# LoRA-adapted linear layer, then a masked S4D convolution with residual

A Trainium2 kernel in raw Bass, and a series of changes to it. Each change is traced through the code, then its result is given.

In a first phase the kernel loops over batch groups: the tensor engine accumulates the base linear layer (`base`) and the per-sample adapters (`adapters_up`, fed by `adapters_down` through two further banks) in four PSUM banks, and the vector engine adds bias and input and writes `x1_sb`, which goes to DRAM. Operands are split by the scalar and vector engines into F32R high and low parts, and three products replace each full-precision product in the base layer and the convolution (the adapters form all four). The S4D filter is computed in chunks of eight heads during this phase and stored to `k_d`. In a second phase `t_raw` is loaded from `k_d` as Toeplitz blocks, four heads at a time, and per head it is reversed, split into `t_hi` and `t_lo`, multiplied with `u_hi` and `u_lo`, masked, and added to the residual `u_raw` by the gpsimd engine, or for the last head by the vector engine. Five engine streams run in parallel, ordered only by explicit semaphores, and many second-phase buffers are placed over first-phase bytes.

## The inputs

The reference program's inputs, by name, type and shape:

~~~text
x: float32 [128, 64, 1024]
itok_B_6_15: int32 [128]
itok_B_78_3631: int32 [128]
L0_cond_base_weight: float32 [1024, 1024]
L0_cond_base_bias: float32 [1024]
L0_cond_lora_A_w: float32 [32, 16, 1024]
L0_cond_lora_B_w: float32 [32, 1024, 16]
L1_cond_log_dt: float32 [64]
L1_cond_C: float32 [64, 64, 2]
L1_cond_log_A_real: float32 [64, 64]
L1_cond_A_imag: float32 [64, 64]
L1_cond_D: float32 [64]
~~~

## The kernel

This version passes the check below.

~~~python
import math
import concourse.bass as bass
from concourse import mybir
F32 = mybir.dt.float32
F32R = mybir.dt.float32r
BF16 = mybir.dt.bfloat16
I32 = mybir.dt.int32
ALU = mybir.AluOpType
ACT = mybir.ActivationFunctionType
P = 128
BANK = 512
TWO_PI_1 = 6.28125
TWO_PI_2 = math.floor((2 * math.pi - TWO_PI_1) * 2 ** 20) / 2 ** 20
TWO_PI_3 = 2 * math.pi - TWO_PI_1 - TWO_PI_2
LN2_1 = 0.693359375
LN2_2 = math.log(2) - LN2_1
ROUNDER = 1.5 * 2 ** 23
PI_BELOW = 3.1415925
def lora_s4d_kernel(nc, x_t, ids, lengths, w_t, bias_t, lora_a, lora_b, log_dt, c_re, c_im,
                    log_a_re, a_im, d_skip, out):
    n_groups = x_t.shape[0]
    NT = w_t.shape[0]
    L = NT * P
    n_adapters, rank, _ = lora_b.shape
    batch = ids.shape[1]
    G = batch // n_groups
    GH = G // 2
    heads = log_dt.shape[1]
    N = heads * G
    NH = N // 2
    R2 = GH * rank
    n_state = log_a_re.shape[0]
    assert 2 * R2 == P and N == BANK and 2 * n_state == P and L == 1024
    K_LOW = 32
    K_HIGH = L // K_LOW
    CH = 8
    n_chunks = heads // CH
    KPAD = P
    KROW = KPAD + L
    HQ = 4
    O_BANKS = 4
    x1_d = nc.dram_tensor("x1_scratch", [2 * n_groups, P, heads * NT * GH], F32, kind="Internal").ap()
    k_d = nc.dram_tensor("filter_scratch", [heads, KROW], F32, kind="Internal").ap()
    cursor = [((nc.sbuf_base + 63) // 64) * 64]
    def place(name, shape, dt, at=None):
        size = 2 if dt is BF16 else 4
        for n in shape[1:]:
            size *= n
        where = cursor[0] if at is None else at
        if at is None:
            cursor[0] = (where + size + 63) // 64 * 64
        assert where + size <= nc.sbuf_usable_end, (name, where + size)
        return nc.alloc_sbuf_tensor_at(name, shape, dt, offset=where)
    ids_sb = place("ids_sb", [1, batch], I32)
    bias_sb = place("bias_sb", [P, NT], F32)
    len_i = place("len_i", [P, batch], I32)
    len_f = place("len_f", [P, batch], F32)
    l_of = place("l_of", [P, NT], F32)
    mask = place("mask", [P, NT, batch], BF16)
    d_sb = place("d_sb", [1, heads], F32)
    zeros = place("zeros", [heads, KPAD], F32)
    kg_at = cursor[0]
    tiny_names = ["ldt", "lar", "aim", "cre", "cim", "dt", "ea", "xr", "yi", "th", "em1", "turns",
                  "red", "sn", "s2", "cm1", "cs", "nr", "ni", "inv", "t1", "t2", "qr", "qi", "ctr",
                  "cti", "p_cos", "p_sin"]
    tiny = {n: place("k_" + n, [P, heads], F32) for n in tiny_names}
    pow2_i = place("pow2_i", [P, heads], I32)
    low_k = place("low_k", [P, K_LOW], F32)
    high_k = place("high_k", [P, K_HIGH], F32)
    kg = {n: place("kg_" + n, [P, CH, K_LOW], F32)
          for n in ["ang", "arg_hi", "arg_lo", "turns", "sn", "s2", "cs", "mag_hi", "mag_lo",
                    "g", "f", "tmp"]}
    k_sb = place("k_sb", [K_HIGH, CH, K_LOW], F32)
    cursor[0] = max(cursor[0], kg_at + HQ * L * 4)
    w_at = cursor[0]
    w_hi = place("w_hi", [P, NT, NT, P], F32R)
    w_lo = place("w_lo", [P, NT, NT, P], F32R)
    x_raw_at = cursor[0]
    x_raw = [place(f"x_raw{i}", [P, NT, N], F32) for i in range(2)]
    x_split_at = cursor[0]
    x_hi = place("x_hi", [P, NT, N], F32R)
    x_lo = place("x_lo", [P, NT, N], F32R)
    x1_sb = place("x1_sb", [P, 2, heads, NT, GH], F32)
    a_raw = place("a_raw", [P, G, NT, rank], F32)
    a_st = place("a_st", [P, NT, 2, 2, R2], F32R)
    b_raw = place("b_raw", [R2, 2, NT, P], F32)
    b_st = place("b_st", [P, 2, NT, P], F32R)
    own = place("own", [R2, 2, heads, GH], BF16)
    h_low = place("h_low", [R2, N], F32)
    h_own = place("h_own", [R2, N], F32)
    hh = place("hh", [P, N], F32R)
    hl = place("hl", [P, N], F32R)
    W_RAW = 4
    w_raw = [place(f"w_raw{i}", [P, NT, P], F32, at=x_raw_at + NT * N * 4 + i * NT * P * 4)
             for i in range(W_RAW)]
    u_raw = [place(f"u_raw{i}", [P, 2 * n_groups, HQ, NT, GH], F32, at=x_raw_at + i * NT * N * 4) for i in range(2)]
    cursor[0] = w_at
    t_hi, t_lo, u_hi, u_lo = [], [], [], []
    for i in range(2):
        t_hi.append(place(f"t_hi{i}", [P, NT, P], F32R))
        t_lo.append(place(f"t_lo{i}", [P, NT, P], F32R))
        u_hi.append(place(f"u_hi{i}", [P, NT + 1, batch], F32R))
        u_lo.append(place(f"u_lo{i}", [P, NT + 1, batch], F32R))
        if i == 0:
            w_tiles_under_head0 = -(-(cursor[0] - w_at) // (NT * P * 4))
    t_raw = [place("t_raw0", [P, HQ, NT, P], F32, at=kg_at), place("t_raw1", [P, HQ, NT, P], F32)]
    assert cursor[0] <= x_raw_at
    cursor[0] = x_split_at
    OUT_BUFS = 3
    y_sb = [place(f"y_sb{i}", [P, NT, batch], F32) for i in range(2)]
    out_sb = [place(f"out_sb{i}", [P, NT, batch], F32) for i in range(OUT_BUFS)]
    acc = nc.alloc_psum_tensor("acc", [P, 8, BANK], F32)
    H_BANK = O_BANKS
    K_BANK = O_BANKS + 2
    sem = nc.alloc_semaphore
    ld_x = [sem(f"ld_x{i}") for i in range(2)]
    X0_PARTS = 4
    ld_x0 = [sem(f"ld_x0_{i}") for i in range(X0_PARTS)]
    W0_PARTS = 2
    ld_w0 = [sem(f"ld_w0_{i}") for i in range(W0_PARTS)]
    ld_w = [sem(f"ld_w{i}") for i in range(W_RAW)]
    ld_ids, ld_bias, ld_len, ld_k = sem("ld_ids"), sem("ld_bias"), sem("ld_len"), sem("ld_k")
    ld_a, ld_b = sem("ld_a"), sem("ld_b")
    ld_u = [sem(f"ld_u{i}") for i in range(2)]
    ld_t = [sem(f"ld_t{i}") for i in range(2)]
    st_x1, st_k, st_pad = sem("st_x1"), sem("st_k"), sem("st_pad")
    st_last = sem("st_last")
    st_out = [sem(f"st_out{i}") for i in range(OUT_BUFS)]
    c_whi, c_xhi, c_ahi, c_bhi, c_hhi, c_uhi, c_thi = (sem("c_" + n) for n in
                                                      ["whi", "xhi", "ahi", "bhi", "hhi", "uhi", "thi"])
    c_wlo, c_xlo, c_alo, c_blo, c_hlo, c_ulo, c_tlo = (sem("c_" + n) for n in
                                                      ["wlo", "xlo", "alo", "blo", "hlo", "ulo", "tlo"])
    c_last = sem("c_last")
    c_w0hi, c_w0lo = sem("c_w0hi"), sem("c_w0lo")
    c_hlow, c_uhi_early = sem("c_hlow"), sem("c_uhi_early")
    c_hown, c_x1, c_y, c_mask, c_zero = sem("c_hown"), sem("c_x1"), sem("c_y"), sem("c_mask"), sem("c_zero")
    p_iota, p_own, p_out = sem("p_iota"), sem("p_own"), sem("p_out")
    m_h, m_xfree, m_o, m_k, m_y = sem("m_h"), sem("m_xfree"), sem("m_o"), sem("m_k"), sem("m_y")
    f_args, f_funcs, f_factors, f_taken = sem("f_args"), sem("f_funcs"), sem("f_factors"), sem("f_taken")
    v_chain = sem("v_chain")
    def r32(ap):
        return ap.bitcast(F32)
    def reversed_cols(t):
        return t[:, :, ::-1]
    LAST = n_groups - 1
    def y_bank(h):
        return (O_BANKS + 2 * h) % 8
    def w_loaded(t):
        return 16 * (t // W_RAW + (t % W_RAW > 0))
    def a_part(half, part):
        return a_st[:, :, half, part, :].rearrange("p t (g r) -> p g t r", r=rank)
    def u_part(parts, h, g0, g1):
        return parts[h % 2][:, 1:, g0 * G:g1 * G].rearrange("p t (g b) -> p t g b", b=GH)
    def u_source(h, g0, g1):
        return u_raw[h // HQ % 2][:, 2 * g0:2 * g1, h % HQ, :, :].rearrange("p g t b -> p t g b")
    def x1_source(h):
        return x1_sb[:, :, h, :, :].rearrange("p a t b -> p t a b")
    def u_loaded(q):
        return 16 * (q // 2 + 1 + (q % 2 == 0))
    def products(hi_lo_weights, hi_lo_moving):
        (whi, wlo), (mhi, mlo) = hi_lo_weights, hi_lo_moving
        return [(whi, mhi), (whi, mlo), (wlo, mhi)]
    FUNCS_PRE, FUNCS_CHUNK = 3, 6
    with nc.Block() as block:
        @block.sync
        def _(sp):
            def load_x(g):
                sp.dma_start(x_raw[g % 2][:, :, :].rearrange("p t n -> p (t n)"), x_t[g]).then_inc(ld_x[g % 2], 16)
            def load_x0(part):
                w = NT // X0_PARTS
                sp.dma_start(x_raw[0][:, part * w:(part + 1) * w, :].rearrange("p t n -> p (t n)"),
                             x_t[0, :, part * w * N:(part + 1) * w * N]).then_inc(ld_x0[part], 16)
            def adapter_of(g, i):
                b = g * G + i
                row = sp.value_load(ids_sb[0:1, b:b + 1], min_val=0, max_val=n_adapters - 1)
                return bass.DynSlice(row, 1)
            def load_a(g, i, row):
                sp.dma_start(a_raw[:, i, :, :].rearrange("p t r -> p (t r)"),
                             lora_a[row, :, :].rearrange("a p n -> (a p) n")).then_inc(ld_a, 16)
            def load_b(g, i, row):
                half, j = divmod(i, GH)
                sp.dma_start(b_raw[j * rank:(j + 1) * rank, half, :, :].rearrange("p t n -> p (t n)"),
                             lora_b[row, :, :].rearrange("a r n -> (a r) n")).then_inc(ld_b, 16)
            def load_adapters(g):
                sp.wait_ge(c_alo, 2 * g)
                sp.wait_ge(c_blo, g)
                for i in range(G):
                    row = adapter_of(g, i)
                    load_a(g, i, row)
                    load_b(g, i, row)
            def load_w(t):
                if t >= W_RAW:
                    if t == W_RAW:
                        sp.wait_ge(c_w0lo, W0_PARTS)
                    else:
                        sp.wait_ge(c_wlo, t - W_RAW)
                sp.dma_start(w_raw[t % W_RAW][:, :, :].rearrange("p t n -> p (t n)"), w_t[t])\
                  .then_inc(ld_w[t % W_RAW], 16)
            def load_t(q):
                if q >= 2:
                    sp.wait_ge(c_tlo, HQ * (q - 1))
                src = bass.AP(k_d.tensor, q * HQ * KROW + KPAD - (P - 1), [[1, P], [KROW, HQ], [1, L]])
                sp.dma_start(t_raw[q % 2][:, :, :, :].rearrange("p h t n -> p h (t n)"), src).then_inc(ld_t[q % 2], 16)
            def load_u(q, g0=0, g1=n_groups):
                if q >= 2:
                    sp.wait_ge(p_out, HQ * (q - 1))
                w = HQ * NT * GH
                sp.dma_start(u_raw[q % 2][:, 2 * g0:2 * g1, :, :, :].rearrange("p g h t b -> p g (h t b)"),
                             x1_d[2 * g0:2 * g1, :, q * w:(q + 1) * w].rearrange("g p w -> p g w")).then_inc(ld_u[q % 2], 16)
            for part in range(X0_PARTS):
                if part < W0_PARTS:
                    w = NT // W0_PARTS
                    sp.dma_start(w_raw[0][:, part * w:(part + 1) * w, :].rearrange("p t n -> p (t n)"),
                                 w_t[0, :, part * w * P:(part + 1) * w * P]).then_inc(ld_w0[part], 16)
                load_x0(part)
                if part == 0:
                    sp.dma_start(ids_sb[:, :], ids).then_inc(ld_ids, 16)
            sp.wait_ge(ld_ids, 16)
            load_w(1)
            for i in range(G):
                load_a(0, i, adapter_of(0, i))
            load_w(2)
            for i in range(G):
                load_b(0, i, adapter_of(0, i))
            for t in range(3, W_RAW):
                load_w(t)
            sp.dma_start(bias_sb[:, :], bias_t).then_inc(ld_bias, 16)
            sp.dma_start(tiny["ldt"][:, :], bass.AP(log_dt.tensor, 0, [[0, P], [1, heads]])).then_inc(ld_k, 16)
            for half in range(2):
                part = slice(half * n_state, (half + 1) * n_state)
                for n, src in (("lar", log_a_re), ("aim", a_im), ("cre", c_re), ("cim", c_im)):
                    sp.dma_start(tiny[n][part, :], src).then_inc(ld_k, 16)
            sp.dma_start(d_sb[:, :], d_skip).then_inc(ld_k, 16)
            sp.dma_start(len_i[:, :], bass.AP(lengths.tensor, 0, [[0, P], [1, batch]])).then_inc(ld_len, 16)
            for t in range(W_RAW, NT):
                load_w(t)
            sp.wait_ge(c_zero, 1)
            sp.dma_start(k_d[:, 0:KPAD], zeros[:, :]).then_inc(st_pad, 16)
            sp.wait_ge(c_wlo, NT - 1)
            load_x(1)
            for g in range(n_groups):
                if g + 1 < n_groups:
                    load_adapters(g + 1)
                if 2 <= g < 2 + n_chunks:
                    c = g - 2
                    sp.wait_ge(f_taken, c + 1)
                    dst = bass.AP(k_d.tensor, c * CH * KROW + KPAD, [[K_LOW, K_HIGH], [KROW, CH], [1, K_LOW]])
                    sp.dma_start(dst, k_sb[:, :, :]).then_inc(st_k, 16)
                if g == n_groups - 1:
                    sp.wait_ge(c_x1, NT * g)
                    sp.wait_ge(st_x1, 16 * g)
                    load_u(0, 0, g)
                    sp.wait_ge(st_k, 16 * n_chunks)
                    sp.wait_ge(st_pad, 16)
                    load_t(0)
                sp.wait_ge(c_x1, NT * (g + 1))
                sp.dma_start(x1_d[2 * g:2 * g + 2].rearrange("a p w -> p a w"),
                             x1_sb[:, :, :, :, :].rearrange("p a h t b -> p a (h t b)")).then_inc(st_x1, 16)
                if g + 2 < n_groups:
                    load_x(g + 2)
            sp.wait_ge(m_o, NT * n_groups)
            load_t(1)
            sp.wait_ge(st_x1, 16 * n_groups)
            load_u(0, n_groups - 1, n_groups)
            load_u(1)
            for h in range(heads - 1):
                sp.wait_ge(p_out, h + 1)
                sp.dma_start(out[h], out_sb[h % OUT_BUFS][:, :, :].rearrange("p t b -> p (t b)"))\
                  .then_inc(st_out[h % OUT_BUFS], 16)
                q, r = divmod(h, HQ)
                if r == HQ - 1 and q + 2 < heads // HQ:
                    load_u(q + 2)
                    load_t(q + 2)
            for half in range(2):
                tiles = slice(half * NT // 2, (half + 1) * NT // 2)
                sp.wait_ge(c_last, half + 1)
                sp.dma_start(out[heads - 1, :, tiles.start * batch:tiles.stop * batch],
                             out_sb[(heads - 1) % OUT_BUFS][:, tiles, :].rearrange("p t b -> p (t b)"))\
                  .then_inc(st_last, 16)
            sp.wait_ge(st_last, 32)
            for i in range(OUT_BUFS):
                sp.wait_ge(st_out[i], 16 * len(range(i, heads - 1, OUT_BUFS)))
        @block.scalar
        def _(act):
            def copy(dst, src):
                return act.activation(dst, src, ACT.Copy)
            def split_w0(part):
                act.wait_ge(ld_w0[part], 16)
                ks = slice(part * NT // W0_PARTS, (part + 1) * NT // W0_PARTS)
                copy(w_hi[:, 0, ks, :], w_raw[0][:, ks, :]).then_inc(c_w0hi, 1)
            def split_w(t):
                act.wait_ge(ld_w[t % W_RAW], w_loaded(t))
                copy(w_hi[:, t, :, :], w_raw[t % W_RAW][:, :, :]).then_inc(c_whi, 1)
            def split_x(g, t):
                if g == 0:
                    act.wait_ge(ld_x0[t * X0_PARTS // NT], 16)
                elif t == 0:
                    act.wait_ge(ld_x[g % 2], 16 * ((g + 1) // 2))
                if g > 0:
                    act.wait_ge(m_xfree, NT * (g - 1) + t + 1)
                copy(x_hi[:, t, :], x_raw[g % 2][:, t, :]).then_inc(c_xhi, 1)
            def split_a(g):
                act.wait_ge(ld_a, 16 * G * (g + 1))
                if g > 0:
                    act.wait_ge(m_h, g)
                for half in range(2):
                    copy(a_part(half, 0), a_raw[:, half * GH:(half + 1) * GH, :, :]).then_inc(c_ahi, 1)
            def split_b(g):
                act.wait_ge(ld_b, 16 * G * (g + 1))
                if g > 0:
                    act.wait_ge(m_o, NT * g)
                copy(b_st[0:R2, :, :, :], b_raw[:, :, :, :]).then_inc(c_bhi, 1)
            def split_h(g):
                act.wait_ge(m_h, g + 1)
                copy(h_low[:, :], acc[R2:P, H_BANK + g % 2, :]).then_inc(c_hlow, 1)
                act.wait_ge(c_hown, g + 1)
                if g > 0:
                    act.wait_ge(m_o, NT * g)
                for rows in (slice(0, R2), slice(R2, P)):
                    copy(hh[rows, :], h_own[:, :]).then_inc(c_hhi, 1)
            def filter_pre():
                act.wait_ge(ld_k, 16 * 10)
                act.wait_ge(f_args, 1)
                act.activation(tiny["th"][:, :], tiny["xr"][:, :], ACT.Tanh, scale=0.5).then_inc(f_funcs, 1)
                act.wait_ge(f_args, 2)
                act.activation(tiny["sn"][:, :], tiny["red"][:, :], ACT.Sin).then_inc(f_funcs, 1)
                act.activation(tiny["s2"][:, :], tiny["red"][:, :], ACT.Sin, scale=0.5).then_inc(f_funcs, 1)
            def filter_chunk(c):
                act.wait_ge(f_args, 2 + 3 * c + 1)
                act.activation(kg["mag_hi"][:, :, :], kg["arg_hi"][:, :, :], ACT.Exp).then_inc(f_funcs, 1)
                act.activation(kg["mag_lo"][:, :, :], kg["arg_lo"][:, :, :], ACT.Exp).then_inc(f_funcs, 1)
                for i in range(2):
                    act.wait_ge(f_args, 2 + 3 * c + 2 + i)
                    act.activation(kg["sn"][:, :, :], kg["ang"][:, :, :], ACT.Sin).then_inc(f_funcs, 1)
                    act.activation(kg["s2"][:, :, :], kg["ang"][:, :, :], ACT.Sin, scale=0.5).then_inc(f_funcs, 1)
            for part in range(W0_PARTS):
                split_w0(part)
                for t in range(part * NT // 4, (part + 1) * NT // 4):
                    split_x(0, t)
            for t in range(W0_PARTS * NT // 4, NT):
                split_x(0, t)
            split_w(1)
            split_a(0)
            split_w(2)
            split_b(0)
            split_h(0)
            for t in range(3, NT):
                split_w(t)
            for g in range(n_groups):
                if g == 0:
                    filter_pre()
                if 1 <= g <= n_chunks:
                    filter_chunk(g - 1)
                if g + 1 < n_groups:
                    split_a(g + 1)
                    for t in range(NT):
                        split_x(g + 1, t)
                    split_b(g + 1)
                    split_h(g + 1)
            def free_parts(h):
                if h == 0:
                    act.wait_ge(m_o, NT * (n_groups - 1) + w_tiles_under_head0)
                elif h == 1:
                    act.wait_ge(m_o, NT * n_groups)
                else:
                    act.wait_ge(m_y, h - 1)
            def split_t(h):
                q, r = divmod(h, HQ)
                act.wait_ge(ld_t[q % 2], 16 * (q // 2 + 1))
                copy(t_hi[h % 2][:, :, :], reversed_cols(t_raw[q % 2][:, r, :, :])).then_inc(c_thi, 1)
            def split_u_early(h):
                act.wait_ge(ld_u[0], 16)
                copy(u_part(u_hi, h, 0, LAST), u_source(h, 0, LAST)).then_inc(c_uhi_early, 1)
            def split_u(h):
                q, r = divmod(h, HQ)
                if q == 0:
                    act.wait_ge(c_x1, NT * n_groups)
                    copy(u_part(u_hi, h, LAST, n_groups), x1_source(h)).then_inc(c_uhi, 1)
                else:
                    act.wait_ge(ld_u[q % 2], u_loaded(q))
                    copy(u_part(u_hi, h, 0, n_groups), u_source(h, 0, n_groups)).then_inc(c_uhi, 1)
            for h in range(heads):
                free_parts(h)
                split_t(h)
                if h < HQ:
                    split_u_early(h)
                split_u(h)
        @block.vector
        def _(dve):
            links = [0]
            def link(ins):
                links[0] += 1
                ins.then_inc(v_chain, 1)
                dve.wait_ge(v_chain, links[0])
            def minus_hi(dst, src, hi):
                return dve.tensor_tensor(dst, src, r32(hi), ALU.subtract)
            def split_w0(part):
                dve.wait_ge(c_w0hi, part + 1)
                ks = slice(part * NT // W0_PARTS, (part + 1) * NT // W0_PARTS)
                minus_hi(w_lo[:, 0, ks, :], w_raw[0][:, ks, :], w_hi[:, 0, ks, :]).then_inc(c_w0lo, 1)
            def split_w(t):
                dve.wait_ge(c_whi, t)
                minus_hi(w_lo[:, t, :, :], w_raw[t % W_RAW][:, :, :], w_hi[:, t, :, :]).then_inc(c_wlo, 1)
            def split_x(g, t):
                dve.wait_ge(c_xhi, NT * g + t + 1)
                minus_hi(x_lo[:, t, :], x_raw[g % 2][:, t, :], x_hi[:, t, :]).then_inc(c_xlo, 1)
            def split_a(g):
                for half in range(2):
                    dve.wait_ge(c_ahi, 2 * g + half + 1)
                    minus_hi(a_part(half, 1), a_raw[:, half * GH:(half + 1) * GH, :, :],
                             a_part(half, 0)).then_inc(c_alo, 1)
            def split_b(g):
                dve.wait_ge(c_bhi, g + 1)
                minus_hi(b_st[R2:P, :, :, :], b_raw[:, :, :, :], b_st[0:R2, :, :, :]).then_inc(c_blo, 1)
            def keep_own(g):
                if g == 0:
                    dve.wait_ge(p_own, 3)
                dve.wait_ge(c_hlow, g + 1)
                link(dve.tensor_tensor(h_low[:, :], acc[0:R2, H_BANK + g % 2, :], h_low[:, :], ALU.add))
                dve.tensor_tensor(h_own[:, :], h_low[:, :], own[:, :, :, :].rearrange("p a h b -> p (a h b)"),
                                  ALU.mult).then_inc(c_hown, 1)
            def split_h(g):
                dve.wait_ge(c_hhi, 2 * g + 1)
                for rows in (slice(0, R2), slice(R2, P)):
                    minus_hi(hl[rows, :], h_own[:, :], hh[0:R2, :]).then_inc(c_hlo, 1)
            def make_x1(g, t):
                if g == 0 and t == 0:
                    dve.wait_ge(ld_bias, 16)
                if g > 0 and t == 0:
                    dve.wait_ge(st_x1, 16 * g)
                dve.wait_ge(m_o, NT * g + t + 1)
                dve.scalar_tensor_tensor(
                    out=x1_sb[:, :, :, t, :].rearrange("p a h b -> p (a h) b"),
                    in0=acc[:, (NT * g + t) % O_BANKS, :].rearrange("p (c b) -> p c b", b=GH),
                    scalar=bias_sb[:, t:t + 1],
                    in1=x_raw[g % 2][:, t, :].rearrange("p (c b) -> p c b", b=GH),
                    op0=ALU.add, op1=ALU.add).then_inc(c_x1, 1)
            def make_mask():
                dve.wait_ge(ld_len, 16)
                dve.wait_ge(p_iota, 3)
                link(dve.tensor_copy(len_f[:, :], len_i[:, :]))
                for t in range(NT):
                    dve.tensor_scalar(mask[:, t, :], len_f[:, :], l_of[:, t:t + 1], None,
                                      ALU.is_gt).then_inc(c_mask, 1)
            def reduce_angle(ang, turns):
                link(dve.tensor_scalar(turns, ang, 1 / (2 * math.pi), ROUNDER, ALU.mult, ALU.add))
                link(dve.tensor_scalar(turns, turns, ROUNDER, None, ALU.subtract))
                for part in (TWO_PI_1, TWO_PI_2, TWO_PI_3):
                    link(dve.scalar_tensor_tensor(out=ang, in0=turns, scalar=-part, in1=ang,
                                                  op0=ALU.mult, op1=ALU.add))
                return dve.tensor_scalar(ang, ang, PI_BELOW, -PI_BELOW, ALU.min, ALU.max)
            k = {n: t[:, :] for n, t in tiny.items()}
            def mul(o, a, b):
                link(dve.tensor_tensor(k[o], k[a], k[b], ALU.mult))
            def filter_exponents():
                def exponential(o, v):
                    link(dve.tensor_scalar(k["t1"], k[v], 1 / math.log(2), ROUNDER, ALU.mult, ALU.add))
                    link(dve.tensor_scalar(k["t1"], k["t1"], ROUNDER, None, ALU.subtract))
                    link(dve.scalar_tensor_tensor(out=k["t2"], in0=k["t1"], scalar=-LN2_1, in1=k[v],
                                                  op0=ALU.mult, op1=ALU.add))
                    link(dve.scalar_tensor_tensor(out=k["t2"], in0=k["t1"], scalar=-LN2_2, in1=k["t2"],
                                                  op0=ALU.mult, op1=ALU.add))
                    link(dve.tensor_scalar(k["t1"], k["t1"], 127.0, -126.0 + 127.0, ALU.add, ALU.max))
                    link(dve.tensor_scalar(pow2_i[:, :], k["t1"], 254.0, 2.0 ** 23, ALU.min, ALU.mult))
                    link(dve.tensor_scalar(k[o], k["t2"], 1 / math.factorial(8), None, ALU.mult))
                    for n in range(7, 0, -1):
                        link(dve.scalar_tensor_tensor(out=k[o], in0=k[o], scalar=1 / math.factorial(n),
                                                      in1=k["t2"], op0=ALU.add, op1=ALU.mult))
                    link(dve.scalar_tensor_tensor(out=k[o], in0=k[o], scalar=1.0, in1=pow2_i[:, :].bitcast(F32),
                                                  op0=ALU.add, op1=ALU.mult))
                dve.wait_ge(ld_k, 16 * 10)
                exponential("dt", "ldt")
                exponential("ea", "lar")
                dve.scalar_tensor_tensor(out=k["xr"], in0=k["ea"], scalar=-1.0, in1=k["dt"],
                                         op0=ALU.mult, op1=ALU.mult).then_inc(f_args, 1)
                mul("yi", "aim", "dt")
                link(dve.tensor_scalar(k["red"], k["yi"], 0.0, None, ALU.add))
                reduce_angle(k["red"], k["turns"]).then_inc(f_args, 1)
            def filter_factors():
                lo_half, hi_half = slice(0, n_state), slice(n_state, P)
                dve.wait_ge(f_funcs, 1)
                link(dve.tensor_scalar(k["t1"], k["th"], -0.5, 0.5, ALU.mult, ALU.add))
                link(dve.reciprocal(k["t2"], k["t1"]))
                mul("em1", "th", "t2")
                dve.wait_ge(f_funcs, 3)
                link(dve.scalar_tensor_tensor(out=k["cm1"], in0=k["s2"], scalar=-2.0, in1=k["s2"],
                                              op0=ALU.mult, op1=ALU.mult))
                link(dve.tensor_scalar(k["cs"], k["cm1"], 1.0, None, ALU.add))
                mul("t1", "em1", "cs")
                link(dve.tensor_tensor(k["nr"], k["t1"], k["cm1"], ALU.add))
                link(dve.scalar_tensor_tensor(out=k["ni"], in0=k["em1"], scalar=1.0, in1=k["sn"],
                                              op0=ALU.add, op1=ALU.mult))
                mul("t1", "ea", "ea")
                mul("t2", "aim", "aim")
                link(dve.tensor_tensor(k["t1"], k["t1"], k["t2"], ALU.add))
                link(dve.reciprocal(k["inv"], k["t1"]))
                mul("t1", "ni", "aim")
                mul("t2", "nr", "ea")
                link(dve.tensor_tensor(k["t1"], k["t1"], k["t2"], ALU.subtract))
                mul("qr", "t1", "inv")
                mul("t1", "ni", "ea")
                mul("t2", "nr", "aim")
                link(dve.scalar_tensor_tensor(out=k["t1"], in0=k["t1"], scalar=-1.0, in1=k["t2"],
                                              op0=ALU.mult, op1=ALU.subtract))
                mul("qi", "t1", "inv")
                mul("t1", "cre", "qr")
                mul("t2", "cim", "qi")
                link(dve.tensor_tensor(k["ctr"], k["t1"], k["t2"], ALU.subtract))
                mul("t1", "cre", "qi")
                mul("t2", "cim", "qr")
                link(dve.tensor_tensor(k["cti"], k["t1"], k["t2"], ALU.add))
                for o, half, src, by in (("p_cos", lo_half, "ctr", 2.0), ("p_cos", hi_half, "cti", -2.0),
                                         ("p_sin", lo_half, "cti", -2.0), ("p_sin", hi_half, "ctr", -2.0)):
                    link(dve.tensor_scalar(tiny[o][half, :], tiny[src][half, :], by, None, ALU.mult))
            def filter_chunk(c):
                k = {n: t[:, :, :] for n, t in kg.items()}
                hs = slice(c * CH, (c + 1) * CH)
                def by_head(n):
                    return tiny[n][:, hs].unsqueeze(2).to_broadcast([P, CH, K_LOW])
                def by_power(t):
                    return t[:, :].unsqueeze(1).to_broadcast([P, CH, K_LOW])
                def power(o, n, t):
                    return dve.tensor_tensor(k[o], by_head(n), by_power(t), ALU.mult)
                def cosine():
                    link(dve.scalar_tensor_tensor(out=k["cs"], in0=k["s2"], scalar=-2.0, in1=k["s2"],
                                                  op0=ALU.mult, op1=ALU.mult))
                    link(dve.tensor_scalar(k["cs"], k["cs"], 1.0, None, ALU.add))
                funcs0 = FUNCS_PRE + FUNCS_CHUNK * c
                if c == 0:
                    dve.wait_ge(p_iota, 3)
                if c > 0:
                    dve.wait_ge(m_k, c)
                link(power("arg_hi", "xr", high_k))
                power("arg_lo", "xr", low_k).then_inc(f_args, 1)
                link(power("ang", "yi", high_k))
                reduce_angle(k["ang"], k["turns"]).then_inc(f_args, 1)
                dve.wait_ge(f_funcs, funcs0 + 4)
                cosine()
                link(dve.tensor_tensor(k["cs"], k["cs"], by_head("p_cos"), ALU.mult))
                link(dve.tensor_tensor(k["tmp"], k["sn"], by_head("p_sin"), ALU.mult))
                link(dve.tensor_tensor(k["g"], k["cs"], k["tmp"], ALU.add))
                link(dve.tensor_tensor(k["g"], k["g"], k["mag_hi"], ALU.mult))
                link(power("ang", "yi", low_k))
                reduce_angle(k["ang"], k["turns"]).then_inc(f_args, 1)
                dve.wait_ge(f_funcs, funcs0 + 6)
                cosine()
                for half, src in ((slice(0, n_state), "cs"), (slice(n_state, P), "sn")):
                    ins = dve.tensor_tensor(kg["f"][half, :, :], kg[src][half, :, :], kg["mag_lo"][half, :, :],
                                            ALU.mult)
                    if src == "cs":
                        link(ins)
                    else:
                        ins.then_inc(f_factors, 1)
            def filter_evac(c):
                dve.wait_ge(m_k, c + 1)
                if c > 0:
                    dve.wait_ge(st_k, 16 * c)
                link(dve.tensor_copy(k_sb[:, :, :].rearrange("a h b -> a (h b)"),
                                     acc[0:K_HIGH, K_BANK + c % 2, 0:CH * K_LOW]))
                first = k_sb[0:1, :, 0:1].rearrange("a h b -> a (h b)")
                dve.tensor_tensor(first, first, d_sb[0:1, c * CH:(c + 1) * CH], ALU.add).then_inc(f_taken, 1)
            def split_t(h):
                q, r = divmod(h, HQ)
                dve.wait_ge(c_thi, h + 1)
                minus_hi(t_lo[h % 2][:, :, :], reversed_cols(t_raw[q % 2][:, r, :, :]),
                         t_hi[h % 2][:, :, :]).then_inc(c_tlo, 1)
            def split_u_early(h):
                dve.wait_ge(c_uhi_early, h + 1)
                minus_hi(u_part(u_lo, h, 0, LAST), u_source(h, 0, LAST),
                         u_part(u_hi, h, 0, LAST)).then_inc(c_ulo, 1)
            def split_u(h):
                dve.wait_ge(c_uhi, h + 1)
                g0, src = (LAST, x1_source(h)) if h < HQ else (0, u_source(h, 0, n_groups))
                minus_hi(u_part(u_lo, h, g0, n_groups), src, u_part(u_hi, h, g0, n_groups)).then_inc(c_ulo, 1)
            dve.memset(zeros[:, :], 0.0).then_inc(c_zero, 1)
            for part in range(W0_PARTS):
                split_w0(part)
                for t in range(part * NT // 4, (part + 1) * NT // 4):
                    split_x(0, t)
            for t in range(W0_PARTS * NT // 4, NT):
                split_x(0, t)
            split_w(1)
            split_a(0)
            split_w(2)
            split_b(0)
            keep_own(0)
            split_h(0)
            for t in range(3, NT):
                split_w(t)
            for g in range(n_groups):
                make_x1(g, 0)
                make_x1(g, 1)
                if g == 0:
                    filter_exponents()
                if 1 <= g <= n_chunks:
                    filter_chunk(g - 1)
                if 2 <= g < 2 + n_chunks:
                    filter_evac(g - 2)
                if g == 2 + n_chunks:
                    make_mask()
                for t in range(2, NT - 2):
                    make_x1(g, t)
                    if g == 0 and t == 3:
                        filter_factors()
                if g < LAST:
                    split_a(g + 1)
                    for t in range(NT):
                        split_x(g + 1, t)
                else:
                    dve.wait_ge(m_o, NT * LAST + w_tiles_under_head0)
                    for part in (u_hi[0], u_lo[0]):
                        dve.memset(r32(part[:, 0, :]), 0.0).then_inc(c_zero, 1)
                    split_t(0)
                    split_u_early(0)
                make_x1(g, NT - 2)
                make_x1(g, NT - 1)
                if g < LAST:
                    split_b(g + 1)
                    keep_own(g + 1)
                    split_h(g + 1)
            def mask_y(h):
                dve.wait_ge(m_y, h + 1)
                if h >= 2:
                    dve.wait_ge(p_out, h - 1)
                banks = acc[:, y_bank(h):y_bank(h) + 2, :].rearrange("p k n -> p (k n)")
                dve.tensor_tensor(y_sb[h % 2][:, :, :].rearrange("p t b -> p (t b)"), banks,
                                  mask[:, :, :].rearrange("p t b -> p (t b)"), ALU.mult).then_inc(c_y, 1)
            def finish_half(half):
                h = heads - 1
                tiles = slice(half * NT // 2, (half + 1) * NT // 2)
                dve.wait_ge(m_y, h + half + 1)
                if half == 0:
                    dve.wait_ge(p_out, h - 1)
                    dve.wait_ge(st_out[h % OUT_BUFS], 16 * (h // OUT_BUFS))
                y = y_sb[h % 2][:, tiles, :]
                link(dve.tensor_tensor(y.rearrange("p t b -> p (t b)"), acc[:, y_bank(h) + half, :],
                                       mask[:, tiles, :].rearrange("p t b -> p (t b)"), ALU.mult))
                dve.tensor_tensor(out_sb[h % OUT_BUFS][:, tiles, :].rearrange("p t (g b) -> p t g b", b=GH),
                                  y.rearrange("p t (g b) -> p t g b", b=GH),
                                  u_source(h, 0, n_groups)[:, tiles, :, :], ALU.add).then_inc(c_last, 1)
            for h in range(heads):
                if h == 1:
                    dve.wait_ge(m_o, NT * n_groups)
                    for part in (u_hi[1], u_lo[1]):
                        dve.memset(r32(part[:, 0, :]), 0.0).then_inc(c_zero, 1)
                if h >= 1:
                    split_t(h)
                    if h < HQ:
                        split_u_early(h)
                split_u(h)
                if h >= 1:
                    mask_y(h - 1)
            for half in range(2):
                finish_half(half)
        @block.gpsimd
        def _(pool):
            flags = dict(allow_small_or_imprecise_dtypes=True)
            pool.iota(l_of[:, :], pattern=[[P, NT]], base=P - 1, channel_multiplier=-1, **flags).then_inc(p_iota, 1)
            pool.iota(low_k[:, :], pattern=[[1, K_LOW]], base=0, channel_multiplier=0, **flags).then_inc(p_iota, 1)
            pool.iota(high_k[:, :], pattern=[[K_LOW, K_HIGH]], base=0, channel_multiplier=0, **flags).then_inc(p_iota, 1)
            mine = own[:, :, :, :].rearrange("p a h b -> p (a h) b")
            pool.memset(mine, 1.0).then_inc(p_own, 1)
            pool.wait_ge(p_own, 1)
            pool.affine_select(out=mine, in_=mine, compare_op=ALU.is_ge, fill=0.0, base=0,
                               pattern=[[0, 2 * heads], [-rank, GH]], channel_multiplier=1).then_inc(p_own, 1)
            pool.wait_ge(p_own, 2)
            pool.affine_select(out=mine, in_=mine, compare_op=ALU.is_ge, fill=0.0, base=rank - 1,
                               pattern=[[0, 2 * heads], [rank, GH]], channel_multiplier=-1).then_inc(p_own, 1)
            for h in range(heads - 1):
                q, r = divmod(h, HQ)
                pool.wait_ge(c_y, h + 1)
                if r == 0:
                    pool.wait_ge(ld_u[q % 2], u_loaded(q))
                if h >= OUT_BUFS:
                    pool.wait_ge(st_out[h % OUT_BUFS], 16 * (h // OUT_BUFS))
                view = "p t (g b) -> p t g b"
                pool.tensor_tensor(out_sb[h % OUT_BUFS][:, :, :].rearrange(view, b=GH),
                                   y_sb[h % 2][:, :, :].rearrange(view, b=GH),
                                   u_source(h, 0, n_groups), ALU.add).then_inc(p_out, 1)
        @block.tensor
        def _(pe):
            def adapters_down(g):
                pe.wait_ge(c_alo, 2 * (g + 1))
                for half in range(2):
                    cols = slice(half * NH, (half + 1) * NH)
                    for t in range(NT):
                        for i, m in enumerate((x_hi, x_lo)):
                            mm = pe.matmul(acc[:, H_BANK + g % 2, cols],
                                           a_st[:, t, half, :, :].rearrange("p k r -> p (k r)"), m[:, t, cols],
                                           start=t == 0 and i == 0, stop=t == NT - 1 and i == 1)
                mm.then_inc(m_h, 1)
            def base(g, t):
                n = NT * g + t
                if n >= O_BANKS:
                    pe.wait_ge(c_x1, n - O_BANKS + 1)
                if g == 0 and t > 0:
                    pe.wait_ge(c_wlo, t)
                for k in range(NT):
                    if g == 0 and t == 0 and k % (NT // W0_PARTS) == 0:
                        pe.wait_ge(c_w0lo, k * W0_PARTS // NT + 1)
                    if t == 0:
                        pe.wait_ge(c_xlo, NT * g + k + 1)
                    pairs = products((w_hi[:, t, k, :], w_lo[:, t, k, :]), (x_hi[:, k, :], x_lo[:, k, :]))
                    for i, (w, m) in enumerate(pairs):
                        mm = pe.matmul(acc[:, n % O_BANKS, :], w, m, start=k == 0 and i == 0, stop=False)
                    if t == NT - 1:
                        mm.then_inc(m_xfree, 1)
            def adapters_up(g, t):
                if t == 0:
                    pe.wait_ge(c_blo, g + 1)
                    pe.wait_ge(c_hlo, 2 * (g + 1))
                    pe.wait_ge(c_hhi, 2 * (g + 1))
                for half in range(2):
                    cols = slice(half * NH, (half + 1) * NH)
                    for i, m in enumerate((hh, hl)):
                        mm = pe.matmul(acc[:, (NT * g + t) % O_BANKS, cols], b_st[:, half, t, :], m[:, cols],
                                       start=False, stop=half == 1 and i == 1)
                mm.then_inc(m_o, 1)
            def filters(c):
                pe.wait_ge(f_factors, c + 1)
                if c >= 2:
                    pe.wait_ge(f_taken, c - 1)
                for h in range(CH):
                    mm = pe.matmul(acc[0:K_HIGH, K_BANK + c % 2, h * K_LOW:(h + 1) * K_LOW],
                                   kg["g"][:, h, :], kg["f"][:, h, :], start=True, stop=True)
                mm.then_inc(m_k, 1)
            for g in range(n_groups):
                lag = 2 if g == 0 else 1
                for t in range(lag):
                    base(g, t)
                adapters_down(g)
                for t in range(lag, NT):
                    base(g, t)
                    adapters_up(g, t - lag)
                    if t == NT - 2 and 1 <= g <= n_chunks:
                        filters(g - 1)
                for t in range(NT - lag, NT):
                    adapters_up(g, t)
            HALF = NT // 2
            for h in range(heads):
                if h < 2:
                    pe.wait_ge(c_zero, 1 + 2 * (h + 1))
                if h == 2:
                    pe.wait_ge(c_x1, NT * n_groups)
                pe.wait_ge(c_tlo, h + 1)
                pe.wait_ge(c_ulo, h + 1 + min(h + 1, HQ))
                if h >= 4:
                    pe.wait_ge(c_y, h - 3)
                for half in range(2):
                    bank = acc[:, y_bank(h) + half, :]
                    blocks = range(HALF * (half + 1))
                    for d in blocks:
                        first = max(d, HALF * half)
                        end = HALF * (half + 1)
                        if end - first == 1:
                            first -= 1
                        src = slice(first - d + 1, end - d + 1)
                        cols = slice((first - HALF * half) * batch, (end - HALF * half) * batch)
                        t_pair = (t_hi[h % 2][:, d, :], t_lo[h % 2][:, d, :])
                        u_pair = (u_hi[h % 2][:, src, :], u_lo[h % 2][:, src, :])
                        for i, (w, m) in enumerate(products(t_pair, u_pair)):
                            mm = pe.matmul(bank[:, cols], w, m.rearrange("p t b -> p (t b)"),
                                           start=d == 0 and i == 0, stop=d == blocks[-1] and i == 2)
                    if half == 1 or h == heads - 1:
                        mm.then_inc(m_y, 1)
def kernel(x, itok_B_6_15, itok_B_78_3631, L0_cond_base_weight, L0_cond_base_bias, L0_cond_lora_A_w,
           L0_cond_lora_B_w, L1_cond_log_dt, L1_cond_C, L1_cond_log_A_real, L1_cond_A_imag, L1_cond_D):
    import numpy as np
    import concourse.bacc as bacc
    from concourse.bass_utils import run_bass_kernel_spmd
    x = np.asarray(x)
    batch, heads, width = x.shape
    n_adapters, rank, _ = np.shape(L0_cond_lora_A_w)
    nt = width // P
    g = P // rank
    xs = x.reshape(batch // g, 2, g // 2, heads, nt, P)[..., ::-1]
    w = np.asarray(L0_cond_base_weight).reshape(nt, P, nt, P)[:, ::-1, :, ::-1]
    la = np.asarray(L0_cond_lora_A_w).reshape(n_adapters, rank, nt, P)[..., ::-1]
    lb = np.asarray(L0_cond_lora_B_w).reshape(n_adapters, nt, P, rank)[:, :, ::-1]
    c = np.asarray(L1_cond_C)
    arrays = {
        "x_t": xs.transpose(0, 5, 4, 1, 3, 2).reshape(batch // g, P, -1),
        "ids": np.asarray(itok_B_6_15).reshape(1, -1),
        "lengths": np.asarray(itok_B_78_3631).reshape(1, -1),
        "w_t": w.transpose(0, 3, 2, 1).reshape(nt, P, -1),
        "bias_t": np.asarray(L0_cond_base_bias).reshape(nt, P)[:, ::-1].T,
        "lora_a": la.transpose(0, 3, 2, 1).reshape(n_adapters, P, -1),
        "lora_b": lb.transpose(0, 3, 1, 2).reshape(n_adapters, rank, -1),
        "log_dt": np.asarray(L1_cond_log_dt).reshape(1, -1),
        "c_re": c[..., 0].T,
        "c_im": c[..., 1].T,
        "log_a_re": np.asarray(L1_cond_log_A_real).T,
        "a_im": np.asarray(L1_cond_A_imag).T,
        "d_skip": np.asarray(L1_cond_D).reshape(1, -1),
    }
    arrays = {n: np.ascontiguousarray(a) for n, a in arrays.items()}
    nc = bacc.Bacc("TRN2", target_bir_lowering=False, num_devices=1)
    aps = [nc.dram_tensor(n, a.shape, mybir.dt.from_np(a.dtype), kind="ExternalInput").ap()
           for n, a in arrays.items()]
    out = nc.dram_tensor("out", [heads, P, nt * batch], F32, kind="ExternalOutput").ap()
    lora_s4d_kernel(nc, *aps, out)
    result = run_bass_kernel_spmd(nc, [arrays], core_ids=[0]).results[0]["out"]
    result = result.reshape(heads, P, nt, batch)[:, ::-1].transpose(3, 0, 2, 1)
    return np.ascontiguousarray(result.reshape(batch, heads, width))
~~~

## The check

Each version is built for the chip and then run in the instruction-level simulator with its race detector on. The run must end, and the outputs must be finite and agree with the reference within bounds. A version can fail by a data race (a PSUM bank conflict among them), a semaphore race, a deadlock, NaN or inf, wrong values, a read of memory that it has not written, or a refusal by the build. The simulator fills memory that was never written with NaN and refuses most reads of bytes that still belong to an earlier tile.

## Change 1, to the kernel above

~~~diff
--- before.py
+++ after.py
@@ -199,6 +199,7 @@
             def load_t(q):
                 if q >= 2:
                     sp.wait_ge(c_tlo, HQ * (q - 1))
+                    sp.wait_ge(m_y, HQ * (q - 1))
                 src = bass.AP(k_d.tensor, q * HQ * KROW + KPAD - (P - 1), [[1, P], [KROW, HQ], [1, L]])
                 sp.dma_start(t_raw[q % 2][:, :, :, :].rearrange("p h t n -> p h (t n)"), src).then_inc(ld_t[q % 2], 16)
             def load_u(q, g0=0, g1=n_groups):
@@ -217,11 +218,12 @@
                     sp.dma_start(ids_sb[:, :], ids).then_inc(ld_ids, 16)
             sp.wait_ge(ld_ids, 16)
             load_w(1)
-            for i in range(G):
-                load_a(0, i, adapter_of(0, i))
+            rows = [adapter_of(0, i) for i in range(G)]
+            for i, row in enumerate(rows):
+                load_a(0, i, row)
             load_w(2)
-            for i in range(G):
-                load_b(0, i, adapter_of(0, i))
+            for i, row in enumerate(rows):
+                load_b(0, i, row)
             for t in range(3, W_RAW):
                 load_w(t)
             sp.dma_start(bias_sb[:, :], bias_t).then_inc(ld_bias, 16)
@@ -752,6 +754,12 @@
                     for d in blocks:
                         first = max(d, HALF * half)
                         end = HALF * (half + 1)
+                        last = d == blocks[-1]
+                        if end - first == 1 and h >= HQ:
+                            q, r = divmod(h, HQ)
+                            mm = pe.matmul(bank[:, (NT // 2 - 1) * batch:], t_raw[q % 2][:, r, d, ::-1],
+                                           u_raw[q % 2][:, :, r, 0, :], start=False, stop=last)
+                            continue
                         if end - first == 1:
                             first -= 1
                         src = slice(first - d + 1, end - d + 1)
@@ -760,7 +768,7 @@
                         u_pair = (u_hi[h % 2][:, src, :], u_lo[h % 2][:, src, :])
                         for i, (w, m) in enumerate(products(t_pair, u_pair)):
                             mm = pe.matmul(bank[:, cols], w, m.rearrange("p t b -> p (t b)"),
-                                           start=d == 0 and i == 0, stop=d == blocks[-1] and i == 2)
+                                           start=d == 0 and i == 0, stop=last and i == 2)
                     if half == 1 or h == heads - 1:
                         mm.then_inc(m_y, 1)
 def kernel(x, itok_B_6_15, itok_B_78_3631, L0_cond_base_weight, L0_cond_base_bias, L0_cond_lora_A_w,
~~~

For heads from `HQ` on, the single-tile block product becomes one matmul reading `t_raw` reversed and `u_raw` directly, `load_t` gains a wait on `m_y`, and the group-0 adapter rows are read once into `rows`. Two things are to be checked: whether a column-reversed F32 slice of `t_raw` is a legal stationary operand, and whether all `G` values in `rows` stay valid until `load_b` uses them.

`t_raw` has the shape `[P, HQ, NT, P]`, so `t_raw[q % 2][:, r, d, ::-1]` walks 128 columns of one tile from the last to the first, with a free step of -1. It stands second in `pe.matmul`, the place of the stationary operand. The compiler back end itself takes the weights from the last column to the first, and the build refuses a negative free step for them. Elsewhere the tile is turned before the tensor engine sees it: `reversed_cols(...)` is the source of a copy and of a subtraction, and `t_hi` and `t_lo` are then read forward. The new branch is taken first at `h` = 4, `half` = 0, `d` = 3, where `end - first` is 4 - 3 = 1. That call is not legal.

`rows` holds `G` results of `value_load`, all made after `sp.wait_ge(ld_ids, 16)`. Only DMA starts follow up to the last `load_b`, with no further `value_load`, and `ids_sb` is filled once, so these values stand. The illegal operand stops the build.

Verdict: the build refuses it.

Result: the version was refused by the build.

~~~text
AssertionError: matmul: the stationary operand (lhsT) lowers to [[4096, 128], [-1, 128]], whose free dimension has a negative step; the compiler back end reads the stationary operand back to front, so lhsT cannot be reversed (the compiler back end: "RHS AP cannot have negative stride")
  line 809, in kernel: lora_s4d_kernel(nc, *aps, out)
  line 682, in lora_s4d_kernel: @block.tensor
  line 760, in _: mm = pe.matmul(bank[:, (NT // 2 - 1) * batch:], t_raw[q % 2][:, r, d, ::-1],
~~~

## Change 2, to the kernel above

~~~diff
--- before.py
+++ after.py
@@ -107,6 +107,7 @@
     assert cursor[0] <= x_raw_at
     cursor[0] = x_split_at
     OUT_BUFS = 3
+    t_full = [place(f"t_full{i}", [P, 2, P], F32) for i in range(2)]
     y_sb = [place(f"y_sb{i}", [P, NT, batch], F32) for i in range(2)]
     out_sb = [place(f"out_sb{i}", [P, NT, batch], F32) for i in range(OUT_BUFS)]
     acc = nc.alloc_psum_tensor("acc", [P, 8, BANK], F32)
@@ -199,6 +200,7 @@
             def load_t(q):
                 if q >= 2:
                     sp.wait_ge(c_tlo, HQ * (q - 1))
+                    sp.wait_ge(m_y, HQ * (q - 1))
                 src = bass.AP(k_d.tensor, q * HQ * KROW + KPAD - (P - 1), [[1, P], [KROW, HQ], [1, L]])
                 sp.dma_start(t_raw[q % 2][:, :, :, :].rearrange("p h t n -> p h (t n)"), src).then_inc(ld_t[q % 2], 16)
             def load_u(q, g0=0, g1=n_groups):
@@ -217,11 +219,12 @@
                     sp.dma_start(ids_sb[:, :], ids).then_inc(ld_ids, 16)
             sp.wait_ge(ld_ids, 16)
             load_w(1)
-            for i in range(G):
-                load_a(0, i, adapter_of(0, i))
+            rows = [adapter_of(0, i) for i in range(G)]
+            for i, row in enumerate(rows):
+                load_a(0, i, row)
             load_w(2)
-            for i in range(G):
-                load_b(0, i, adapter_of(0, i))
+            for i, row in enumerate(rows):
+                load_b(0, i, row)
             for t in range(3, W_RAW):
                 load_w(t)
             sp.dma_start(bias_sb[:, :], bias_t).then_inc(ld_bias, 16)
@@ -752,6 +755,12 @@
                     for d in blocks:
                         first = max(d, HALF * half)
                         end = HALF * (half + 1)
+                        last = d == blocks[-1]
+                        if end - first == 1 and h >= HQ:
+                            q, r = divmod(h, HQ)
+                            mm = pe.matmul(bank[:, (NT // 2 - 1) * batch:], t_raw[q % 2][:, r, d, ::-1],
+                                           u_raw[q % 2][:, :, r, 0, :], start=False, stop=last)
+                            continue
                         if end - first == 1:
                             first -= 1
                         src = slice(first - d + 1, end - d + 1)
@@ -760,7 +769,7 @@
                         u_pair = (u_hi[h % 2][:, src, :], u_lo[h % 2][:, src, :])
                         for i, (w, m) in enumerate(products(t_pair, u_pair)):
                             mm = pe.matmul(bank[:, cols], w, m.rearrange("p t b -> p (t b)"),
-                                           start=d == 0 and i == 0, stop=d == blocks[-1] and i == 2)
+                                           start=d == 0 and i == 0, stop=last and i == 2)
                     if half == 1 or h == heads - 1:
                         mm.then_inc(m_y, 1)
 def kernel(x, itok_B_6_15, itok_B_78_3631, L0_cond_base_weight, L0_cond_base_bias, L0_cond_lora_A_w,
~~~

The change reserves an unused buffer pair `t_full`, makes the single-tile block product of later heads one matmul on `t_raw` and `u_raw`, adds an `m_y` wait to `load_t`, and keeps adapter rows in `rows`. Two things are to be checked: whether the matmul accepts the reversed `t_raw` slice as its weights, and whether `y_sb` and `out_sb`, moved by `t_full`, overlap only bytes no longer in use.

In the new branch the second argument of `pe.matmul` is `t_raw[q % 2][:, r, d, ::-1]`: 128 F32 columns taken with step -1 as the stationary operand. The compiler back end already reads that operand in reverse column order, and the build does not accept one whose own free dimension runs backwards. `t_full` is reserved but the branch does not read it, so the reversal stays in the operand. `h` = 4, `half` = 0, `d` = 3 is the first case with `end - first` equal to 1 and `h >= HQ`, and the build stops there.

The placement itself holds. `mask_y` matches two banks, 1,024 columns, with `NT * batch`, so `batch` is 128 and each `y_sb` or `out_sb` takes 4 KiB. Counted from `x_split_at`, `t_full` fills 0 to 2 KiB, `y_sb` 2 to 10 and `out_sb` 10 to 22, over `x_hi` (0 to 16) and `x_lo` (16 to 32). The first write, in `mask_y(0)`, follows `dve.wait_ge(m_y, h + 1)`; matmuls complete in program order, so every read of those operands is over. Only the operand is at fault.

Verdict: the build refuses it.

Result: the version was refused by the build.

~~~text
AssertionError: matmul: the stationary operand (lhsT) lowers to [[4096, 128], [-1, 128]], whose free dimension has a negative step; the compiler back end reads the stationary operand back to front, so lhsT cannot be reversed (the compiler back end: "RHS AP cannot have negative stride")
  line 810, in kernel: lora_s4d_kernel(nc, *aps, out)
  line 683, in lora_s4d_kernel: @block.tensor
  line 761, in _: mm = pe.matmul(bank[:, (NT // 2 - 1) * batch:], t_raw[q % 2][:, r, d, ::-1],
~~~

## Change 3, to the kernel above

~~~diff
--- before.py
+++ after.py
@@ -107,6 +107,7 @@
     assert cursor[0] <= x_raw_at
     cursor[0] = x_split_at
     OUT_BUFS = 3
+    t_full = [place(f"t_full{i}", [P, 2, P], F32) for i in range(2)]
     y_sb = [place(f"y_sb{i}", [P, NT, batch], F32) for i in range(2)]
     out_sb = [place(f"out_sb{i}", [P, NT, batch], F32) for i in range(OUT_BUFS)]
     acc = nc.alloc_psum_tensor("acc", [P, 8, BANK], F32)
@@ -130,7 +131,7 @@
                                                       ["whi", "xhi", "ahi", "bhi", "hhi", "uhi", "thi"])
     c_wlo, c_xlo, c_alo, c_blo, c_hlo, c_ulo, c_tlo = (sem("c_" + n) for n in
                                                       ["wlo", "xlo", "alo", "blo", "hlo", "ulo", "tlo"])
-    c_last = sem("c_last")
+    c_last, c_tfull = sem("c_last"), sem("c_tfull")
     c_w0hi, c_w0lo = sem("c_w0hi"), sem("c_w0lo")
     c_hlow, c_uhi_early = sem("c_hlow"), sem("c_uhi_early")
     c_hown, c_x1, c_y, c_mask, c_zero = sem("c_hown"), sem("c_x1"), sem("c_y"), sem("c_mask"), sem("c_zero")
@@ -199,6 +200,8 @@
             def load_t(q):
                 if q >= 2:
                     sp.wait_ge(c_tlo, HQ * (q - 1))
+                    if q >= 3:
+                        sp.wait_ge(c_tfull, HQ * (q - 2))
                 src = bass.AP(k_d.tensor, q * HQ * KROW + KPAD - (P - 1), [[1, P], [KROW, HQ], [1, L]])
                 sp.dma_start(t_raw[q % 2][:, :, :, :].rearrange("p h t n -> p h (t n)"), src).then_inc(ld_t[q % 2], 16)
             def load_u(q, g0=0, g1=n_groups):
@@ -217,11 +220,12 @@
                     sp.dma_start(ids_sb[:, :], ids).then_inc(ld_ids, 16)
             sp.wait_ge(ld_ids, 16)
             load_w(1)
-            for i in range(G):
-                load_a(0, i, adapter_of(0, i))
+            rows = [adapter_of(0, i) for i in range(G)]
+            for i, row in enumerate(rows):
+                load_a(0, i, row)
             load_w(2)
-            for i in range(G):
-                load_b(0, i, adapter_of(0, i))
+            for i, row in enumerate(rows):
+                load_b(0, i, row)
             for t in range(3, W_RAW):
                 load_w(t)
             sp.dma_start(bias_sb[:, :], bias_t).then_inc(ld_bias, 16)
@@ -368,6 +372,9 @@
                 q, r = divmod(h, HQ)
                 act.wait_ge(ld_t[q % 2], 16 * (q // 2 + 1))
                 copy(t_hi[h % 2][:, :, :], reversed_cols(t_raw[q % 2][:, r, :, :])).then_inc(c_thi, 1)
+                if h >= HQ:
+                    copy(t_full[h % 2][:, :, :],
+                         reversed_cols(t_raw[q % 2][:, r, NT // 2 - 1::NT // 2, :])).then_inc(c_tfull, 1)
             def split_u_early(h):
                 act.wait_ge(ld_u[0], 16)
                 copy(u_part(u_hi, h, 0, LAST), u_source(h, 0, LAST)).then_inc(c_uhi_early, 1)
~~~

The scalar engine now also copies two reversed blocks of `t_raw` into a new buffer `t_full`, counted by `c_tfull`, on which `load_t` waits, and group 0's adapter rows are read once. Two things are to be checked: whether `t_full` lies only over bytes whose last access is ordered before the copy, and whether the `c_tfull` threshold in `load_t` covers every copy from the slot being refilled.

`t_full` is two buffers of 2 x 128 F32 values, 1 KiB each, placed first at `x_split_at`. They cover exactly the 2 KiB of `x_hi[:, 0, :]`. Those bytes are written by the scalar engine's `split_x`, read by the vector engine before it raises `c_xlo`, and read by the matmuls of `adapters_down` and `base`, which come after waits on `c_xlo`. The first copy into `t_full` is at `h` = 4, behind `act.wait_ge(m_y, h - 1)`, a count of 3. The PSUM page of the Trainium skill says that matmuls complete in program order, so all first-phase reads are finished. `y_sb` and `out_sb` now end at 22 KiB, inside the 32 KiB of `x_hi` and `x_lo`, and are also written behind `m_y`.

`load_t(q)` refills the slot of block `q - 2`. Its last head is `HQ * (q - 1) - 1`, and since counting starts at `h` = `HQ`, that head's copy brings `c_tfull` to `HQ * (q - 2)`, the awaited value. For `q` = 2 the slot held heads 0 to 3, which make no such copy. The threshold covers every copy.

Verdict: it passes the check.

Result: the version passed the check.

## Change 4, on top of change 3

~~~diff
--- before.py
+++ after.py
@@ -200,8 +200,6 @@
             def load_t(q):
                 if q >= 2:
                     sp.wait_ge(c_tlo, HQ * (q - 1))
-                    if q >= 3:
-                        sp.wait_ge(c_tfull, HQ * (q - 2))
                 src = bass.AP(k_d.tensor, q * HQ * KROW + KPAD - (P - 1), [[1, P], [KROW, HQ], [1, L]])
                 sp.dma_start(t_raw[q % 2][:, :, :, :].rearrange("p h t n -> p h (t n)"), src).then_inc(ld_t[q % 2], 16)
             def load_u(q, g0=0, g1=n_groups):
@@ -750,6 +748,8 @@
                 if h == 2:
                     pe.wait_ge(c_x1, NT * n_groups)
                 pe.wait_ge(c_tlo, h + 1)
+                if h >= HQ:
+                    pe.wait_ge(c_tfull, h - HQ + 1)
                 pe.wait_ge(c_ulo, h + 1 + min(h + 1, HQ))
                 if h >= 4:
                     pe.wait_ge(c_y, h - 3)
@@ -759,6 +759,11 @@
                     for d in blocks:
                         first = max(d, HALF * half)
                         end = HALF * (half + 1)
+                        last = d == blocks[-1]
+                        if end - first == 1 and h >= HQ:
+                            mm = pe.matmul(bank[:, (HALF - 1) * batch:], t_full[h % 2][:, half, :],
+                                           u_raw[h // HQ % 2][:, :, h % HQ, 0, :], start=False, stop=last)
+                            continue
                         if end - first == 1:
                             first -= 1
                         src = slice(first - d + 1, end - d + 1)
@@ -767,7 +772,7 @@
                         u_pair = (u_hi[h % 2][:, src, :], u_lo[h % 2][:, src, :])
                         for i, (w, m) in enumerate(products(t_pair, u_pair)):
                             mm = pe.matmul(bank[:, cols], w, m.rearrange("p t b -> p (t b)"),
-                                           start=d == 0 and i == 0, stop=d == blocks[-1] and i == 2)
+                                           start=d == 0 and i == 0, stop=last and i == 2)
                     if half == 1 or h == heads - 1:
                         mm.then_inc(m_y, 1)
 def kernel(x, itok_B_6_15, itok_B_78_3631, L0_cond_base_weight, L0_cond_base_bias, L0_cond_lora_A_w,
~~~

The tensor engine now waits on `c_tfull` and uses `t_full` with `u_raw` in one matmul for the single-tile block of later heads, while `load_t` no longer waits on `c_tfull`. Two things are to be checked: whether the remaining waits order the refill of `t_raw` after the copy into `t_full`, and whether `t_full` and `u_raw` are overwritten only after the matmul has read them.

For block `q - 2` the last head is h = `HQ * (q - 1) - 1`. Its `t_full` copy follows the `t_hi` copy on the scalar engine, so `c_tlo` says nothing about it. But `load_t(q)` is called only after `sp.wait_ge(p_out, h + 1)` for that same h. `p_out` follows `c_y`, `c_y` follows `m_y`, and the tensor engine raises `m_y` for head h after `pe.wait_ge(c_tfull, h - HQ + 1)`. For `q` = 3 this is head 7 and a count of 4: the copies of heads 4 to 7, all of `t_raw[1]`. Block 0 makes none. The refill comes after every copy.

`t_full[h % 2]` is next written at head `h + 2`, behind `free_parts`, which waits for `m_y` at `h + 1`. Matmuls complete in program order, as the PSUM page of the Trainium skill states, so head `h` has read it. `load_u(q)` waits for `p_out` at `HQ * (q - 1)`, and through `c_y` and `m_y` the matmuls on the old `u_raw` slot are finished. Both buffers survive their readers.

Verdict: it passes the check.

Result: the version passed the check.

## Change 5, on top of change 4

~~~diff
--- before.py
+++ after.py
@@ -200,6 +200,8 @@
             def load_t(q):
                 if q >= 2:
                     sp.wait_ge(c_tlo, HQ * (q - 1))
+                    if q >= 3:
+                        sp.wait_ge(c_tfull, HQ * (q - 2))
                 src = bass.AP(k_d.tensor, q * HQ * KROW + KPAD - (P - 1), [[1, P], [KROW, HQ], [1, L]])
                 sp.dma_start(t_raw[q % 2][:, :, :, :].rearrange("p h t n -> p h (t n)"), src).then_inc(ld_t[q % 2], 16)
             def load_u(q, g0=0, g1=n_groups):
@@ -748,8 +750,6 @@
                 if h == 2:
                     pe.wait_ge(c_x1, NT * n_groups)
                 pe.wait_ge(c_tlo, h + 1)
-                if h >= HQ:
-                    pe.wait_ge(c_tfull, h - HQ + 1)
                 pe.wait_ge(c_ulo, h + 1 + min(h + 1, HQ))
                 if h >= 4:
                     pe.wait_ge(c_y, h - 3)
~~~

The change puts the `c_tfull` wait back into `load_t` and removes the tensor engine's own wait on `c_tfull` before the matmul that reads `t_full`. Two things are to be checked: whether the tensor engine's remaining waits on `c_tlo` and `c_ulo` order that matmul after the copy into `t_full`, and whether the `c_tfull` threshold in `load_t` covers every copy from the `t_raw` slot being refilled.

`c_tlo` at `h + 1` traces back to the scalar engine's `t_hi` copy, which is issued before the copy into `t_full`, so it does not cover the latter. `c_ulo` does. For `h >= HQ` its threshold is `h + 1 + 4`: four increments from `split_u_early` and one per `split_u`, so `split_u(h)` is included. That subtraction waits for `c_uhi` at `h + 1`, raised by the scalar engine's copy in `split_u(h)`, which is queued after the `t_full` copy of the same head. The Trainium skill's TensorE page calls the scalar engine's queue strict FIFO, and the kernel's counts, such as `c_xhi`, already rely on its copies finishing in that order, so the earlier copy is finished by then. The matmul reads a written `t_full`.

`load_t(q)` refills the slot of block `q - 2`. The copy of its last head, `HQ * (q - 1) - 1`, is increment number `HQ * (q - 2)` of `c_tfull`, because the first comes at head `HQ`. For `q` = 3 that is 4, heads 4 to 7 from `t_raw[1]`. For `q` = 2 the slot's heads 0 to 3 make no copy. The threshold covers all of them.

Verdict: it passes the check.

Result: the version passed the check.

## Change 6, to the kernel above

~~~diff
--- before.py
+++ after.py
@@ -579,13 +579,12 @@
                     split_x(0, t)
             for t in range(W0_PARTS * NT // 4, NT):
                 split_x(0, t)
+            split_a(0)
             split_w(1)
-            split_a(0)
-            split_w(2)
             split_b(0)
             keep_own(0)
             split_h(0)
-            for t in range(3, NT):
+            for t in range(2, NT):
                 split_w(t)
             for g in range(n_groups):
                 make_x1(g, 0)
~~~

On the vector engine, `split_a(0)` moves ahead of `split_w(1)`, and `split_w(2)` moves behind `split_h(0)` into the loop over the remaining weight tiles. Two things are to be checked: whether the waits among `keep_own(0)`, `adapters_down`, `base` and `split_w` stay free of a cycle in the new order, and whether each `c_wlo` count still stands for the weight tile that `base` and `load_w` expect.

In the new order the vector engine reaches `keep_own(0)` after both `split_w0` parts, all `split_x(0, t)`, `split_a(0)`, `split_w(1)` and `split_b(0)`. `keep_own(0)` waits for `c_hlow`, which needs `m_h` from `adapters_down(0)`. With `lag` = 2 that call stands behind `base(0, 0)` and `base(0, 1)`, which ask for `c_w0lo` up to 2, `c_xlo` up to 8 and `c_wlo` 1, and it asks for `c_alo` 2; all of these are raised earlier. `base(0, 2)`, the first to need `split_w(2)`, comes after `adapters_down(0)`. The scalar engine issues its part of tile 2 before `split_h(0)`, and `load_w(6)`, held for `c_wlo` 2, stands behind the loads of group 0's adapters. No wait closes a cycle.

`c_wlo` is raised only by `split_w`, still called for 1, then 2 to 7 in ascending order; `split_a` raises `c_alo`. A count of `t` therefore still means tile `t`. In group 0 `base` waits for `t`, and for `t` above `W_RAW` `load_w(t)` waits for `t - W_RAW`, the tile that last used its slot. Each count keeps its meaning.

Verdict: it passes the check.

Result: the version passed the check.
